# GpSimd masking of attention probabilities: each tile split into two column halves that start as soon as their exponential is ready

A Trainium2 kernel in raw Bass, reviewed for correctness before it was run.

## The reference

~~~python
import numpy as np
import jax
import jax.numpy as jnp
def _softmax(x, axis=-1):
    return jax.nn.softmax(x, axis=axis)
def _gelu(x):
    return jax.nn.gelu(x, approximate=True)
def _silu(x):
    return jax.nn.silu(x)
def _sigmoid(x):
    return jax.nn.sigmoid(x)
def _layernorm(x, axis=-1, eps=1e-05):
    m = jnp.mean(x, axis=axis, keepdims=True)
    v = jnp.var(x, axis=axis, keepdims=True)
    return (x - m) / jnp.sqrt(v + eps)
def _scatter_add(tgt, idx, src, axis=0):
    return tgt.at[idx].add(src)
def _segment_sum(src, seg, n):
    return jax.ops.segment_sum(src, seg, n)
kernel_name = 'mk_adj_seq_d4_adj_r2_c84df9'
def setup_inputs(seed: int=0):
    np.random.seed(seed)
    _w = jnp.asarray
    def _rec_inputs():
        import jax
        import jax.numpy as jnp
        _gk = jax.random.key(seed)
        x = 7.22e-05 + 1 * jax.random.normal(jax.random.fold_in(_gk, 1), (8, 1024, 256), jnp.float32)
        _a = jax.random.bernoulli(jax.random.fold_in(_gk, 2), 0.0078125, (8, 1024, 1024))
        _a = jnp.logical_or(_a, jnp.eye(1024, dtype=bool))
        _af = _a.astype(jnp.float32)
        adj = _af
        return (x, adj)
    x, adj = _rec_inputs()
    def _L0_gnn_setup():
        import jax, jax.numpy as jnp
        import numpy as np
        BS, N, H = (8, 1024, 256)
        NEG_INF = -1000000000.0
        LEAKY_SLOPE = 0.01
        key = jax.random.key(seed)
        ks = jax.random.split(key, 8)
        feats = jax.random.normal(ks[0], (BS, N, H), dtype=jnp.float32)
        adj = jax.random.randint(ks[1], (BS, N, N), 0, 2).astype(jnp.float32)
        adj = jnp.maximum(adj, jnp.eye(N, dtype=jnp.float32)[None])
        s = 1.0 / np.sqrt(H)
        return {'feats': feats, 'adj_mat': adj, 'fc_w': jax.random.normal(ks[2], (H, H), dtype=jnp.float32) * s, 'fc_b': jax.random.normal(ks[3], (H,), dtype=jnp.float32) * s, 'q_w': jax.random.normal(ks[4], (1, H), dtype=jnp.float32) * s, 'q_b': jax.random.normal(ks[5], (1,), dtype=jnp.float32) * s, 'k_w': jax.random.normal(ks[6], (1, H), dtype=jnp.float32) * s, 'k_b': jax.random.normal(ks[7], (1,), dtype=jnp.float32) * s}
    _L0_gnn_all = _L0_gnn_setup()
    _L0_gnn_in = {k: v for k, v in _L0_gnn_all.items() if k in ('fc_w', 'fc_b', 'q_w', 'q_b', 'k_w', 'k_b')}
    del _L0_gnn_all
    def _L1_gnn_setup():
        import jax, jax.numpy as jnp
        import numpy as np
        import math
        EMBED = 256
        DFF = 256
        B, N = (8, 1024)
        key = jax.random.key(seed)
        ks = jax.random.split(key, 8)
        node_fts = jax.random.normal(ks[0], (B, N, EMBED), dtype=jnp.float32)
        rel_edges = jax.random.randint(ks[1], (B, N, N), 0, 2).astype(jnp.float32)
        s = 1.0 / math.sqrt(EMBED)
        Wq = jax.random.normal(ks[2], (EMBED, DFF), dtype=jnp.float32) * s
        bq = jnp.zeros((DFF,), dtype=jnp.float32)
        Wk = jax.random.normal(ks[3], (EMBED, DFF), dtype=jnp.float32) * s
        bk = jnp.zeros((DFF,), dtype=jnp.float32)
        Wc = jax.random.normal(ks[4], (EMBED, EMBED), dtype=jnp.float32) * s
        gamma = jnp.ones((EMBED,), dtype=jnp.float32)
        beta = jnp.zeros((EMBED,), dtype=jnp.float32)
        return {'node_fts': node_fts, 'rel_edges': rel_edges, 'Wq': Wq, 'bq': bq, 'Wk': Wk, 'bk': bk, 'Wc': Wc, 'gamma': gamma, 'beta': beta}
    _L1_gnn_all = _L1_gnn_setup()
    _L1_gnn_in = {k: v for k, v in _L1_gnn_all.items() if k in ('Wq', 'bq', 'Wk', 'bk', 'Wc', 'gamma', 'beta')}
    del _L1_gnn_all
    def _L2_gnn_setup():
        import jax, jax.numpy as jnp
        import numpy as np
        B, N, D, H = (8, 512, 256, 8)
        DK = D // H
        LN_EPS = 1e-05
        ADJ_MIN = 1e-08
        def _layer_norm(x, gamma, beta):
            mu = jnp.mean(x, axis=-1, keepdims=True)
            var = jnp.mean(jnp.square(x - mu), axis=-1, keepdims=True)
            return (x - mu) * jax.lax.rsqrt(var + LN_EPS) * gamma + beta
        key = jax.random.key(seed)
        ks = jax.random.split(key, 12)
        x = jax.random.normal(ks[0], (B, N, D), dtype=jnp.float32)
        adj = jax.random.uniform(ks[1], (B, N, N), dtype=jnp.float32)
        adj = adj / jnp.sum(adj, axis=-1, keepdims=True)
        s = 1.0 / np.sqrt(D)
        Wq = jax.random.normal(ks[2], (D, D), dtype=jnp.float32) * s
        bq = jnp.zeros((D,), dtype=jnp.float32)
        Wk = jax.random.normal(ks[3], (D, D), dtype=jnp.float32) * s
        bk = jnp.zeros((D,), dtype=jnp.float32)
        Wv = jax.random.normal(ks[4], (D, D), dtype=jnp.float32) * s
        bv = jnp.zeros((D,), dtype=jnp.float32)
        Wo = jax.random.normal(ks[5], (D, D), dtype=jnp.float32) * s
        bo = jnp.zeros((D,), dtype=jnp.float32)
        gamma = jnp.ones((D,), dtype=jnp.float32)
        beta = jnp.zeros((D,), dtype=jnp.float32)
        return {'x': x, 'adj': adj, 'Wq': Wq, 'bq': bq, 'Wk': Wk, 'bk': bk, 'Wv': Wv, 'bv': bv, 'Wo': Wo, 'bo': bo, 'gamma': gamma, 'beta': beta}
    _L2_gnn_all = _L2_gnn_setup()
    _L2_gnn_in = {k: v for k, v in _L2_gnn_all.items() if k in ('Wq', 'bq', 'Wk', 'bk', 'Wv', 'bv', 'Wo', 'bo', 'gamma', 'beta')}
    del _L2_gnn_all
    def _L3_gnn_setup():
        import jax, jax.numpy as jnp
        import numpy as np
        import math
        D_MODEL = 256
        NHEAD = 8
        HEAD_DIM = D_MODEL // NHEAD
        LN_EPS = 1e-05
        def _layernorm(x, g, b):
            mu = jnp.mean(x, axis=-1, keepdims=True)
            var = jnp.mean(jnp.square(x - mu), axis=-1, keepdims=True)
            return (x - mu) * jax.lax.rsqrt(var + LN_EPS) * g + b
        key = jax.random.key(seed)
        ks = jax.random.split(key, 12)
        B, N, D = (4, 1024, D_MODEL)
        s = 1.0 / math.sqrt(D)
        inp = {'hidden': jax.random.normal(ks[0], (B, N, D), jnp.float32), 'adjacency': (jax.random.uniform(ks[1], (B, N, N)) > 0.98).astype(jnp.float32), 'Wq': jax.random.normal(ks[2], (D, D), jnp.float32) * s, 'bq': jnp.zeros((D,), jnp.float32), 'Wk': jax.random.normal(ks[3], (D, D), jnp.float32) * s, 'bk': jnp.zeros((D,), jnp.float32), 'Wv': jax.random.normal(ks[4], (D, D), jnp.float32) * s, 'bv': jnp.zeros((D,), jnp.float32), 'Wo': jax.random.normal(ks[5], (D, D), jnp.float32) * s, 'bo': jnp.zeros((D,), jnp.float32), 'g1': jnp.ones((D,), jnp.float32), 'b1': jnp.zeros((D,), jnp.float32), 'g2': jnp.ones((D,), jnp.float32), 'b2': jnp.zeros((D,), jnp.float32), 'Wf1': jax.random.normal(ks[6], (D, 4 * D), jnp.float32) * s, 'bf1': jnp.zeros((4 * D,), jnp.float32), 'Wf2': jax.random.normal(ks[7], (4 * D, D), jnp.float32) * (1.0 / math.sqrt(4 * D)), 'bf2': jnp.zeros((D,), jnp.float32)}
        return inp
    _L3_gnn_all = _L3_gnn_setup()
    _L3_gnn_in = {k: v for k, v in _L3_gnn_all.items() if k in ('Wq', 'bq', 'Wk', 'bk', 'Wv', 'bv', 'Wo', 'bo', 'g1', 'b1', 'g2', 'b2', 'Wf1', 'bf1', 'Wf2', 'bf2')}
    del _L3_gnn_all
    return {'x': x, 'adj': adj, 'L0_gnn_fc_w': _L0_gnn_in['fc_w'], 'L0_gnn_fc_b': _L0_gnn_in['fc_b'], 'L0_gnn_q_w': _L0_gnn_in['q_w'], 'L0_gnn_q_b': _L0_gnn_in['q_b'], 'L0_gnn_k_w': _L0_gnn_in['k_w'], 'L0_gnn_k_b': _L0_gnn_in['k_b'], 'L1_gnn_Wq': _L1_gnn_in['Wq'], 'L1_gnn_bq': _L1_gnn_in['bq'], 'L1_gnn_Wk': _L1_gnn_in['Wk'], 'L1_gnn_bk': _L1_gnn_in['bk'], 'L1_gnn_Wc': _L1_gnn_in['Wc'], 'L1_gnn_gamma': _L1_gnn_in['gamma'], 'L1_gnn_beta': _L1_gnn_in['beta'], 'L2_gnn_Wq': _L2_gnn_in['Wq'], 'L2_gnn_bq': _L2_gnn_in['bq'], 'L2_gnn_Wk': _L2_gnn_in['Wk'], 'L2_gnn_bk': _L2_gnn_in['bk'], 'L2_gnn_Wv': _L2_gnn_in['Wv'], 'L2_gnn_bv': _L2_gnn_in['bv'], 'L2_gnn_Wo': _L2_gnn_in['Wo'], 'L2_gnn_bo': _L2_gnn_in['bo'], 'L2_gnn_gamma': _L2_gnn_in['gamma'], 'L2_gnn_beta': _L2_gnn_in['beta'], 'L3_gnn_Wq': _L3_gnn_in['Wq'], 'L3_gnn_bq': _L3_gnn_in['bq'], 'L3_gnn_Wk': _L3_gnn_in['Wk'], 'L3_gnn_bk': _L3_gnn_in['bk'], 'L3_gnn_Wv': _L3_gnn_in['Wv'], 'L3_gnn_bv': _L3_gnn_in['bv'], 'L3_gnn_Wo': _L3_gnn_in['Wo'], 'L3_gnn_bo': _L3_gnn_in['bo'], 'L3_gnn_g1': _L3_gnn_in['g1'], 'L3_gnn_b1': _L3_gnn_in['b1'], 'L3_gnn_g2': _L3_gnn_in['g2'], 'L3_gnn_b2': _L3_gnn_in['b2'], 'L3_gnn_Wf1': _L3_gnn_in['Wf1'], 'L3_gnn_bf1': _L3_gnn_in['bf1'], 'L3_gnn_Wf2': _L3_gnn_in['Wf2'], 'L3_gnn_bf2': _L3_gnn_in['bf2']}
def reference(x, adj, L0_gnn_fc_w, L0_gnn_fc_b, L0_gnn_q_w, L0_gnn_q_b, L0_gnn_k_w, L0_gnn_k_b, L1_gnn_Wq, L1_gnn_bq, L1_gnn_Wk, L1_gnn_bk, L1_gnn_Wc, L1_gnn_gamma, L1_gnn_beta, L2_gnn_Wq, L2_gnn_bq, L2_gnn_Wk, L2_gnn_bk, L2_gnn_Wv, L2_gnn_bv, L2_gnn_Wo, L2_gnn_bo, L2_gnn_gamma, L2_gnn_beta, L3_gnn_Wq, L3_gnn_bq, L3_gnn_Wk, L3_gnn_bk, L3_gnn_Wv, L3_gnn_bv, L3_gnn_Wo, L3_gnn_bo, L3_gnn_g1, L3_gnn_b1, L3_gnn_g2, L3_gnn_b2, L3_gnn_Wf1, L3_gnn_bf1, L3_gnn_Wf2, L3_gnn_bf2):
    import jax
    import jax.numpy as jnp
    def _L0_gnn_ref(feats, adj_mat, fc_w, fc_b, q_w, q_b, k_w, k_b):
        import jax, jax.numpy as jnp
        import numpy as np
        BS, N, H = (8, 1024, 256)
        NEG_INF = -1000000000.0
        LEAKY_SLOPE = 0.01
        feat_proj = jnp.einsum('bnh,oh->bno', feats, fc_w) + fc_b
        q = jnp.einsum('bnh,oh->bno', feat_proj, q_w) + q_b
        k = jnp.einsum('bnh,oh->bno', feat_proj, k_w) + k_b
        logits = q + jnp.swapaxes(k, 2, 1)
        masked = logits + (1.0 - adj_mat) * NEG_INF
        masked = jnp.where(masked >= 0, masked, LEAKY_SLOPE * masked)
        atten = jax.nn.softmax(masked, axis=-1)
        out = jnp.einsum('bnm,bmh->bnh', atten, feat_proj)
        return out + feats
    def _L1_gnn_ref(node_fts, rel_edges, Wq, bq, Wk, bk, Wc, gamma, beta):
        import jax, jax.numpy as jnp
        import numpy as np
        import math
        EMBED = 256
        DFF = 256
        B, N = (8, 1024)
        denom = math.sqrt(DFF)
        q = node_fts @ Wq + bq
        k = node_fts @ Wk + bk
        scores = jnp.einsum('bod,bid->boi', q, k) / denom
        mask = rel_edges == 0
        scores = jnp.where(mask, -1e+18, scores)
        attn = jax.nn.softmax(scores, axis=2)
        attn = jnp.where(mask, 0.0, attn)
        ctx = jnp.einsum('boi,bie->boe', attn, node_fts) @ Wc
        x = node_fts + ctx
        mu = jnp.mean(x, axis=-1, keepdims=True)
        var = jnp.mean(jnp.square(x - mu), axis=-1, keepdims=True)
        out = (x - mu) * jax.lax.rsqrt(var + 1e-05) * gamma + beta
        return out
    def _L2_gnn_ref(x, adj, Wq, bq, Wk, bk, Wv, bv, Wo, bo, gamma, beta):
        import jax, jax.numpy as jnp
        import numpy as np
        B, N, D, H = (8, 512, 256, 8)
        DK = D // H
        LN_EPS = 1e-05
        ADJ_MIN = 1e-08
        def _layer_norm(x, gamma, beta):
            mu = jnp.mean(x, axis=-1, keepdims=True)
            var = jnp.mean(jnp.square(x - mu), axis=-1, keepdims=True)
            return (x - mu) * jax.lax.rsqrt(var + LN_EPS) * gamma + beta
        b, n, d = x.shape
        q = (x @ Wq.T + bq).reshape(b, n, H, DK).transpose(0, 2, 1, 3)
        k = (x @ Wk.T + bk).reshape(b, n, H, DK).transpose(0, 2, 1, 3)
        v = (x @ Wv.T + bv).reshape(b, n, H, DK).transpose(0, 2, 1, 3)
        logits = jnp.einsum('bhqd,bhkd->bhqk', q, k) / np.sqrt(DK)
        logits = logits + jnp.log(jnp.clip(adj, ADJ_MIN, None))[:, None, :, :]
        attn = jax.nn.softmax(logits, axis=-1)
        out = jnp.einsum('bhqk,bhkd->bhqd', attn, v)
        out = out.transpose(0, 2, 1, 3).reshape(b, n, d)
        out = out @ Wo.T + bo
        return _layer_norm(x + out, gamma, beta)
    def _L3_gnn_ref(hidden, adjacency, Wq, bq, Wk, bk, Wv, bv, Wo, bo, g1, b1, g2, b2, Wf1, bf1, Wf2, bf2):
        import jax, jax.numpy as jnp
        import numpy as np
        import math
        D_MODEL = 256
        NHEAD = 8
        HEAD_DIM = D_MODEL // NHEAD
        LN_EPS = 1e-05
        def _layernorm(x, g, b):
            mu = jnp.mean(x, axis=-1, keepdims=True)
            var = jnp.mean(jnp.square(x - mu), axis=-1, keepdims=True)
            return (x - mu) * jax.lax.rsqrt(var + LN_EPS) * g + b
        B, N, D = hidden.shape
        H, Hd = (NHEAD, HEAD_DIM)
        normed = _layernorm(hidden, g1, b1)
        q = (normed @ Wq + bq).reshape(B, N, H, Hd).transpose(0, 2, 1, 3)
        k = (normed @ Wk + bk).reshape(B, N, H, Hd).transpose(0, 2, 1, 3)
        v = (normed @ Wv + bv).reshape(B, N, H, Hd).transpose(0, 2, 1, 3)
        logits = jnp.einsum('bhnd,bhmd->bhnm', q, k) / math.sqrt(Hd)
        adj = adjacency[:, None, :, :]
        logits = logits + (2.0 * adj - 1.0)
        weights = jax.nn.softmax(logits, axis=-1)
        weights = weights * (0.25 + 0.75 * adj)
        weights = weights / jnp.maximum(weights.sum(axis=-1, keepdims=True), 1e-06)
        attended = jnp.einsum('bhnm,bhmd->bhnd', weights, v)
        attended = attended.transpose(0, 2, 1, 3).reshape(B, N, D)
        hidden = hidden + attended @ Wo + bo
        h2 = _layernorm(hidden, g2, b2)
        ff = jax.nn.gelu(h2 @ Wf1 + bf1, approximate=False) @ Wf2 + bf2
        return hidden + ff
    x = _L0_gnn_ref(x, adj, L0_gnn_fc_w, L0_gnn_fc_b, L0_gnn_q_w, L0_gnn_q_b, L0_gnn_k_w, L0_gnn_k_b)
    x = _L1_gnn_ref(x, adj, L1_gnn_Wq, L1_gnn_bq, L1_gnn_Wk, L1_gnn_bk, L1_gnn_Wc, L1_gnn_gamma, L1_gnn_beta)
    x = _L2_gnn_ref(x, adj, L2_gnn_Wq, L2_gnn_bq, L2_gnn_Wk, L2_gnn_bk, L2_gnn_Wv, L2_gnn_bv, L2_gnn_Wo, L2_gnn_bo, L2_gnn_gamma, L2_gnn_beta)
    x = _L3_gnn_ref(x, adj, L3_gnn_Wq, L3_gnn_bq, L3_gnn_Wk, L3_gnn_bk, L3_gnn_Wv, L3_gnn_bv, L3_gnn_Wo, L3_gnn_bo, L3_gnn_g1, L3_gnn_b1, L3_gnn_g2, L3_gnn_b2, L3_gnn_Wf1, L3_gnn_bf1, L3_gnn_Wf2, L3_gnn_bf2)
    return x
_drawn_inputs = setup_inputs
def setup_inputs(seed=0):
    import zlib
    import numpy as np
    out = dict(_drawn_inputs(seed))
    spreads = {'L1_gnn_bq': (0.0, 0.1),
     'L1_gnn_bk': (0.0, 0.8),
     'L1_gnn_gamma': (1.0, 0.2),
     'L1_gnn_beta': (0.0, 0.1),
     'L2_gnn_bq': (0.0, 0.1),
     'L2_gnn_bk': (0.0, 0.8),
     'L2_gnn_bv': (0.0, 0.1),
     'L2_gnn_bo': (0.0, 0.1),
     'L2_gnn_gamma': (1.0, 0.2),
     'L2_gnn_beta': (0.0, 0.1),
     'L3_gnn_bq': (0.0, 0.676),
     'L3_gnn_bk': (0.0, 0.8),
     'L3_gnn_bv': (0.0, 0.1),
     'L3_gnn_bo': (0.0, 0.1),
     'L3_gnn_g1': (1.0, 0.2),
     'L3_gnn_b1': (0.0, 0.1),
     'L3_gnn_g2': (1.0, 0.2),
     'L3_gnn_b2': (0.0, 0.1),
     'L3_gnn_bf1': (0.0, 0.1),
     'L3_gnn_bf2': (0.0, 0.1)}
    factors = {}
    for name, (base, spread) in spreads.items():
        noise = np.random.default_rng([zlib.crc32(name.encode()), seed]).standard_normal(out[name].shape)
        drawn = base * np.exp(spread * noise) if base else spread * noise
        out[name] = jnp.asarray(drawn.astype(out[name].dtype))
    for name, factor in factors.items():
        out[name] = (out[name] * factor).astype(out[name].dtype)
    return out
~~~

## The kernel before

This version passed the check below.

Parts that the change does not touch are left out, as marked.

~~~python
from contextlib import ExitStack
import concourse.bass as bass
from concourse import mybir
F32 = mybir.dt.float32
BF16 = mybir.dt.bfloat16
ACT = mybir.ActivationFunctionType
ALU = mybir.AluOpType
AX = mybir.AxisListType
P = 128
N = 1024
D = 256
T = N // P
C = D // P
HALF = 512
H = 8
DK = D // H
FF = 4 * D
F = FF // P
AUG = 3 * DK + 1
LAG = 3
RING = 4
POOL_TILES = (0, 2, 3, 5, 7)
DVE_TILES = tuple(t for t in range(T) if t not in POOL_TILES)
EARLY_EXPS = (1, 2, 5, 6)
EARLY_MASKS = (3, 4, 6, 7)
EPS = 1e-5
AUG_DMAS = 6
AUG_COUNT = 16 * 2 * AUG_DMAS
LOWEST = -3.0e38
LINEAR = [
# ... lines 31 to 40 left out
PART_UNITS = [(0, 0, 0), (0, 1, 0), (0, 0, 1), (0, 1, 1), (1, 0, 0), (1, 0, 1), (1, 1, 0), (1, 1, 1)]
UPPER = ("proj0", "q2.1", "k2.1", "v2", "q3.1", "k3.1", "v3")
UNITS = [(name, i, owners[i % len(owners)]) for name, units, owners in LINEAR for i in units]
PLACE = {(name, i): at for at, (name, i, _) in enumerate(UNITS)}
N_LIN = len(UNITS)
N_ACT = sum(o == "A" for _, _, o in UNITS)
N_DVE = N_LIN - N_ACT
LIN_BANKS = 4
def bank_of(name, i):
    return PLACE[(name, i)] % LIN_BANKS + (LIN_BANKS if name in UPPER else 0)
CONSTS = 8
NORM_ORDER = [(0, 0, 0), (0, 1, 0), (0, 2, 0), (0, 0, 1), (0, 1, 1), (0, 3, 0), (0, 2, 1), (0, 3, 1),
              *((1, i, 1) for i in range(4))]
SCALED_AFTER = {(1, 0): 0, (2, 0): 1, (0, 1): 2, (2, 1): 3}
NORMS = T + len(NORM_ORDER)
DVE_STEPS = 127
DVE_STEPS_START = 10
START = 3
# ... lines 59 to 62 left out
def build(nc, a, out):
    B = out.shape[0]
    with ExitStack() as ctx:
        def sb(name, shape, dt=F32):
            return ctx.enter_context(nc.sbuf_tensor(name, shape, dt))
        def sem(name):
            return ctx.enter_context(nc.semaphore(name))
        ps = ctx.enter_context(nc.psum_tensor("ps", [P, 8, HALF], F32))
# ... lines 71 to 212 left out
        per_graph = [(x_loaded, 16), (ones_loaded, 16), (lin_done, PLACE[("x_t", 0)]),
                     (act_emptied, emptied_before("x_t", 0)[0]), (x_biased, 1), (dve_emptied, N_DVE),
                     (dve_step, DVE_STEPS - DVE_STEPS_START), (hi_ready, 8 * C), (nat_done, 2 * H * T),
                     (max_done, 2 * H * T), (st_done, 2 * H * 2 * T), (exp_done, 2 * H * 2 * T),
                     (masked_dve, 2 * H * len(DVE_TILES)), (masked_pool, 2 * H * len(POOL_TILES)),
                     (pv_done, 2 * H * T), (o_normal, 6), (inverted, 4), (residual, 3), (ff2_done, 4), (ff2_emptied, 4), (stored, 64)]
        per_graph += [(s, 32) for s in mask_loaded] + [(s, AUG_COUNT) for s in aug_loaded]
# ... lines 220 to 226 left out
        def norm_count(b, layer, i, k):
            return b * NORMS + T + NORM_ORDER.index((layer, i, k)) + 1
        def att(b, layer, h, per, c):
            pair, k = h
            return (b * (2 * H) + pair * 2) * per + (layer * H + k) * per + c
        FIRST = (0, 0)
# ... lines 233 to 235 left out
        def rows_moved(b, layer, h, i):
            return att(b, layer, h, 32, -32 * i)
        def max_rows_in(b, layer, h, i):
            return att(b, layer, h, 8, -8 * i)
        def number(head):
            pair, k = head
# ... lines 242 to 260 left out
        def _(sp):
# ... lines 262 to 270 left out
            def load_adjacency(at, t):
                sp.dma_start(mask[:, t, :], a["adj"][at, t * P:(t + 1) * P, :]).then_inc(mask_loaded[t], 16)
            load(fcw, tiled("L0_gnn_fc_w"), True)
            for key, name in (("q_w", "L0_gnn_q_w"), ("k_w", "L0_gnn_k_w"), ("fc_b", "L0_gnn_fc_b"),
# ... lines 275 to 301 left out
            def graph(b, last):
                for t in range(T):
                    sp.wait_ge(mask_used, b * T + t + 1)
                    sp.dma_start(mask[:, t, :], a["adj_t"][b - 1, t * P:(t + 1) * P, :]).then_inc(mask_loaded[t], 16)
                load_x(b - 1 if last else b)
                sp.wait_ge(y_ready, b * T + T)
                sp.dma_start(k_aug[AUG - 1:AUG, :, :], minus_one[:, :]).then_inc(ones_loaded, 16)
                for layer in range(2):
                    def max_row(h):
                        if h >= 2:
                            sp.wait_ge(max_row_in[h % 2], max_rows_in(b, layer, (0, h), h % 2))
                            sp.sem_inc(passed, 1)
                        sp.wait_ge(rows_taken, att(b, layer, (0, h), 1, 1))
                        sp.dma_start(q_aug[AUG - 1:AUG, h, :], max_rows[h % 2][:, :]).then_inc(max_row_in[h % 2], 16)
                    for g in range(C):
# ... lines 317 to 329 left out
                    for h in range(H):
                        if h + 2 < H:
                            max_row(h + 2)
                        sp.wait_ge(o_out, att(b, layer, (0, h), 1, 1))
                        r, g = DK * (h % 4), h // 4
                        for c in range(2):
                            cut = slice(c * HALF, (c + 1) * HALF)
                            for dst, at in ((o_t, 2 * DK * c), (sums_t, 2 * DK * c + DK)):
                                sp.dma_start(dst[r:r + DK, g, cut], o_raw[h % 2][at:at + DK, :])\
                                  .then_inc(o_moved[h % 2], 16)
                if not last:
# ... lines 341 to 351 left out
        def _(pe):
# ... lines 353 to 396 left out
            def features_by(name, i, weight, half, m):
                bank = free_bank(name, i)
                for c in range(C):
                    last = nc.tensor.matmul(ps[:, bank, :], weight[:, c, m * P:(m + 1) * P],
                                            y_t[:, c, half * HALF:(half + 1) * HALF],
                                            start=(c == 0), stop=(c == C - 1))
                last.then_inc(lin_done, 1)
# ... lines 404 to 419 left out
            def attend(b, layer, t):
                base = b * 2 * T + layer * T
                if t < T:
# ... lines 423 to 425 left out
                    for k in range(T):
                        last = nc.tensor.transpose(flat[:, 4 * HALF + k * P:4 * HALF + (k + 1) * P],
                                                   scores[:, t % 3, k * P:(k + 1) * P], ident[:, :])
                    last.then_inc(t_done, 1)
# ... lines 430 to 438 left out
            def head(b, layer, h, i, scores_two_ahead, first=False):
                for t in range(T):
                    rows_now = t == 2 and (scores_two_ahead or i == 0)
                    if rows_now:
                        pe.wait_ge(exp_done, att(b, layer, h, 2 * T, 2 * t))
                        rows_of_maxima(b, layer, ahead(h), 1 - i)
                    if scores_two_ahead:
# ... lines 446 to 448 left out
                    for c in range(2):
                        if c == 1 and rows_now:
                            pe.wait_ge(rows_taken, att(b, layer, ahead(h), 1, 1))
                        if c == 1 and first and t == 0:
                            pe.wait_ge(rows_taken, att(b, layer, h, 1, 1))
                        pe.wait_ge(exp_done, att(b, layer, h, 2 * T, 2 * t + c - 1))
                        for m in range(2):
                            last = nc.tensor.matmul(ps[64 * m:64 * m + 64, 4 + c, :],
                                                    k_aug[0:AUG, number(h), t * P + 64 * m:t * P + 64 * m + 64],
                                                    q_aug[0:AUG, number(h), c * HALF:(c + 1) * HALF],
                                                    start=True, stop=True)
                        last.then_inc(st_done, 1)
# ... lines 461 to 464 left out
            def scores_for_maximum(b, layer, h, t, wait=True):
                if wait:
                    pe.wait_ge(max_done, att(b, layer, h, T, t - 1))
                for c in range(2):
                    for m in range(2):
                        last = nc.tensor.matmul(ps[64 * m:64 * m + 64, 2 * (t % 2) + c, :],
                                                q_aug[0:AUG - 1, number(h), t * P + 64 * m:t * P + 64 * m + 64],
                                                k_aug[0:AUG - 1, number(h), c * HALF:(c + 1) * HALF],
                                                start=True, stop=True)
                last.then_inc(nat_done, 1)
            def rows_of_maxima(b, layer, h, i):
                pe.wait_ge(max_cast, att(b, layer, h, 1, 1))
                nc.tensor.transpose(ps[0:T, 5, 0:P // 2].bitcast(BF16), row_max_bf[i][:, :],
                                    ident_bf[:, :]).then_inc(rows_done, 1)
            def with_values(b, layer, h, i, t):
                if t in DVE_TILES:
                    pe.wait_ge(masked_dve, att(b, layer, h, len(DVE_TILES), DVE_TILES.index(t) + 1))
                else:
                    pe.wait_ge(masked_pool, att(b, layer, h, len(POOL_TILES), POOL_TILES.index(t) + 1))
                if t == 0:
                    pe.wait_ge(v_ready, att(b, layer, h, 1, 1))
                    pe.wait_ge(o_out, att(b, layer, h, 1, -1))
                for c in range(2):
                    last = nc.tensor.matmul(ps[64 * c:64 * c + 64, 6 + i, :], v_head[i][:, t, :],
                                            probs[:, t % RING, c * HALF:(c + 1) * HALF],
                                            start=(t == 0), stop=(t == T - 1))
                last.then_inc(pv_done, 1)
# ... lines 492 to 521 left out
            def next_keys(b):
# ... lines 523 to 527 left out
                for i in range(2):
                    bank = free_bank("key0", i)
                    for c in range(C):
                        last = nc.tensor.matmul(ps[:, bank, :], key_w[:, c, :], x_t[:, c, i * HALF:(i + 1) * HALF],
                                                start=(c == 0), stop=(c == C - 1))
                    last.then_inc(lin_done, 1)
# ... lines 534 to 540 left out
            def whole(b, final):
# ... lines 542 to 555 left out
                for t in range(T + 2):
                    if t < T:
                        if t >= 2:
                            pe.wait_ge(s_ready, b * 2 * T + T + t - 1)
                        for n in range(2):
                            for c in range(C):
                                last = nc.tensor.matmul(ps[:, 2 * (t % 2) + n, :], q_t[:, c, t * P:(t + 1) * P],
                                                        y_t[:, c, n * HALF:(n + 1) * HALF],
                                                        start=(c == 0), stop=(c == C - 1))
                        last.then_inc(s_done, 1)
# ... lines 566 to 572 left out
                for layer, (group, ready, base) in enumerate(((y, y_ready, b * T), (x_hat, normal, b * 2 * T))):
# ... lines 574 to 587 left out
                    if layer == 0:
                        pe.wait_ge(max_done, att(b, 0, (0, H), T, 0))
                        next_keys(b)
                    output_products(b, layer, "o" + n)
# ... lines 592 to 631 left out
        def _(act):
# ... lines 633 to 639 left out
            def empty_turn(b, name, half):
                dst = y_t[:, 0, half * HALF:(half + 1) * HALF]
                if name == "y2_t":
                    empty_copy(b, name, 2 * half, dst)
# ... lines 644 to 651 left out
            def adjacency_exp(b, t):
                if t >= 2:
                    act.wait_ge(g3_ready, b * T + t - 1)
                nc.scalar.activation(mask_exp[:, t % 2, :], mask[:, t, :], ACT.Exp, bias=minus_ones[:, 0:1],
                                     scale=2.0).then_inc(e_ready, 1)
            def head(b, layer, h, i, first=False, final=False, exps=()):
                for t in range(T):
                    if t == 2 and not final:
                        take_rows(b, layer, ahead(h), 1 - i)
                    for c in range(2):
                        act.wait_ge(st_done, att(b, layer, h, 2 * T, 2 * t + c + 1))
                        if c == 0:
                            act.wait_ge(pv_done, att(b, layer, h, T, t - RING + 1))
                        nc.scalar.activation(probs[:, t % RING, c * HALF:(c + 1) * HALF], ps[:, 4 + c, :], ACT.Exp,
                                             scale=DK ** -0.5).then_inc(exp_done, 1)
                    if t == LAG and not first:
                        take_sums(b, layer, ahead(h, -1), 1 - i)
                    if t in exps:
                        adjacency_exp(b, exps.index(t))
            def take_rows(b, layer, h, i):
                act.wait_ge(rows_done, att(b, layer, h, 1, 1))
                act.wait_ge(max_row_in[i], max_rows_in(b, layer, h, i))
                nc.scalar.copy(max_rows[i][:, :], ps[0:T, 5, 0:P // 2].bitcast(BF16)).then_inc(rows_taken, 1)
            def take_sums(b, layer, h, i):
                act.wait_ge(pv_done, att(b, layer, h, T, T))
                act.wait_ge(o_moved[i], rows_moved(b, layer, h, i))
                nc.scalar.copy(o_raw[i][:, :], ps[:, 6 + i, :]).then_inc(o_out, 1)
# ... lines 679 to 692 left out
            def next_keys(b):
                for i in range(4):
                    empty_copy(b, "x_t", i, x_t[:, i % 2, i // 2 * HALF:(i // 2 + 1) * HALF])
                for i in range(2):
                    empty(b, "key0", i, key_row[:, i * HALF:(i + 1) * HALF], bias=qk_const[:, 1:2])
            def next_values(b, tiles):
                for t in tiles:
# ... lines 700 to 704 left out
            def whole(b, final):
                copy_probs(b, 0, 0)
                layer0(b, range(START, T + 2))
                for half in range(2):
                    empty_copy(b, "y1_t", 2 * half, y_t[:, 0, half * HALF:(half + 1) * HALF])
                for i in range(0, 4, 2):
                    empty(b, "q1", i, q_t[:, i // 2, 0:HALF], bias=cols["bq1"][:, i // 2:i // 2 + 1])
                for i in range(0, 4, 2):
                    empty_copy(b, "v1", i, values[:, 2 * i:2 * i + 2, :].rearrange("p t d -> p (t d)"))
# ... lines 714 to 721 left out
                for layer in range(2):
# ... lines 723 to 725 left out
                    for u, (g, q_or_k, half) in enumerate(PART_UNITS):
# ... lines 727 to 729 left out
                        wait_lin(act, b, f"{name}.{g}", half)
                        nc.scalar.activation(parts[g][:, 2 * q_or_k, half * HALF:(half + 1) * HALF],
                                             ps[:, bank_of(f"{name}.{g}", half), :], ACT.Identity,
                                             bias=cols["b" + name][:, g:g + 1]).then_inc(hi_ready, 1)
# ... lines 734 to 764 left out
                for i in range(2 * F):
                    half, f = i // F, i % F
                    if i == F:
                        empty_turn(b, "h_t", 1)
                    empty(b, "ff1", i, hidden[f // 4][:, f % 4, half * HALF:(half + 1) * HALF], ACT.Gelu,
                          bias=bf1[:, f:f + 1])
                if not final:
# ... lines 772 to 783 left out
        def _(dve):
# ... lines 785 to 797 left out
            def empty_turn(name, half):
                dst = y_t[:, 1, half * HALF:(half + 1) * HALF]
                if name == "y2_t":
                    nc.vector.tensor_copy(dst, unit(name, 2 * half + 1)).then_inc(dve_emptied, 1)
                else:
                    k = {"y3_t": "1", "h_t": "2"}[name]
                    nc.vector.tensor_scalar(dst, unit(name, 2 * half + 1), cols["g" + k][:, 1:2],
                                            cols["b" + k][:, 1:2], ALU.mult, ALU.add).then_inc(dve_emptied, 1)
            def copy_probs(b, layer, t):
                base = b * 2 * T + layer * T
# ... lines 808 to 811 left out
            def variances(tiles, negate=False):
# ... lines 813 to 821 left out
                if negate:
                    nc.vector.tensor_scalar(neg_mean[:, tiles[0]:tiles[-1] + 1], mean_var[:, tiles[0]:tiles[-1] + 1, 0],
                                            -1.0, None, ALU.mult)
                nc.vector.tensor_scalar(var_eps[:, tiles[0]:tiles[-1] + 1], mean_var[:, tiles[0]:tiles[-1] + 1, 1],
                                        EPS, None, ALU.add).then_inc(var_ready, 1)
            def normalize(tiles, dst, behind):
                dve.wait_ge(rstd_ready, graph[0] * NORMS + norms[0] - behind + 1)
                for t in tiles:
                    last = nc.vector.tensor_scalar(dst[:, t, :], y[:, t, :], mean_var[:, t, 0:1], rstd[:, t:t + 1],
                                                   ALU.subtract, ALU.mult)
                then(last)
            def heads_moved(b, layer, g):
                for i in range(2):
                    dve.wait_ge(o_moved[i], rows_moved(b, layer, (0, 4 * g + 4 + i), i))
            def invert_sums(g, cut):
                return nc.vector.reciprocal(sums_t[:, g, cut], sums_t[:, g, cut])
            def make_mask3(b, t):
                dve.wait_ge(e_ready, b * T + t + 1)
                if t in DVE_TILES:
                    dve.wait_ge(masked_dve, att(b, 0, (0, H - 1), len(DVE_TILES), DVE_TILES.index(t) + 1))
                else:
                    dve.wait_ge(masked_pool, att(b, 0, (0, H - 1), len(POOL_TILES), POOL_TILES.index(t) + 1))
                nc.vector.scalar_tensor_tensor(mask[:, t, :], mask[:, t, :], 1.0 / 3.0, mask_exp[:, t % 2, :],
                                               ALU.add, ALU.mult).then_inc(g3_ready, 1)
            def head(b, layer, h, i, maxima_two_ahead, spare=None):
                for t in range(T):
                    if maxima_two_ahead:
                        maximum(b, layer, ahead(h, 2), i, t)
                    if t in DVE_TILES:
                        dve.wait_ge(exp_done, att(b, layer, h, 2 * T, 2 * t + 2))
                        p = probs[:, t % RING, :]
                        nc.vector.tensor_tensor(p, p, mask[:, t, :], ALU.mult).then_inc(masked_dve, 1)
                    if spare is not None:
                        spare(t)
                if maxima_two_ahead:
                    cast_maxima(b, layer, ahead(h, 2), i)
            def maximum(b, layer, h, i, t):
                dve.wait_ge(nat_done, att(b, layer, h, T, t + 1))
                nc.vector.tensor_reduce(row_max[i][:, t:t + 1], flat[:, (t % 2) * N:(t % 2 + 1) * N], AX.X, ALU.max)\
                  .then_inc(max_done, 1)
            def cast_maxima(b, layer, h, i):
                dve.wait_ge(max_done, att(b, layer, h, T, T))
                nc.vector.tensor_copy(row_max_bf[i][:, :], row_max[i][:, :]).then_inc(max_cast, 1)
            nc.vector.memset(ones[:, :], 1.0).then_inc(setup_dve, 1)
# ... lines 866 to 873 left out
            for i, key in enumerate(("fc_b", "bv2", "bv3")):
                for c in range(C):
                    nc.vector.tensor_scalar(bias_rep[:, i, c, :], ones[:, :], cols[key][:, c:c + 1], None, ALU.mult)\
                      .then_inc(setup_dve, 1)
            dve.wait_ge(setup_mm, 1)
            for c in range(C):
                nc.vector.tensor_scalar(key_w[:, c, :], ones[:, :], ps[:, 0, c:c + 1], None, ALU.mult)\
                  .then_inc(setup_dve, 1)
            nc.vector.tensor_copy(query_w, ps[:, 1, 0:C]).then_inc(setup_dve, 1)
# ... lines 883 to 889 left out
            def layer0(b, steps):
                for t in steps:
                    if t < T:
# ... lines 893 to 898 left out
                        then(nc.vector.scalar_tensor_tensor(top[:, t:t + 1], top2[:, t:t + 1], 0.01, top2[:, t:t + 1],
                                                            ALU.mult, ALU.max))
                        nc.vector.tensor_scalar(neg_top[:, t:t + 1], top[:, t:t + 1], -1.0, None, ALU.mult)\
                          .then_inc(s_ready, 1)
                    if 0 < t <= T:
# ... lines 904 to 910 left out
                    if t > 2:
# ... lines 912 to 917 left out
                        nc.vector.scalar_tensor_tensor(y[:, u, :], ps[:, 6 + u % 2, 0:D], rden[:, u:u + 1],
                                                       x_in[:, u, :], ALU.mult, ALU.add).then_inc(av_taken, 1)
            def start(b, before):
                wait_all_emptied(dve, before, "proj0", T)
                then(nc.vector.tensor_scalar(slack_q[:, :], q_n[:, :], 0.01, None, ALU.mult))
                layer0(b, range(START))
            def whole(b, final):
# ... lines 925 to 928 left out
                for half in range(2):
                    nc.vector.tensor_copy(y_t[:, 1, half * HALF:(half + 1) * HALF], unit("y1_t", 2 * half + 1))\
                      .then_inc(dve_emptied, 1)
                for i in (1, 3):
                    nc.vector.tensor_scalar(q_t[:, i // 2, HALF:N], unit("q1", i), cols["bq1"][:, i // 2:i // 2 + 1],
                                            None, ALU.add).then_inc(dve_emptied, 1)
                for i in (1, 3):
                    nc.vector.tensor_copy(values[:, 2 * i:2 * i + 2, :].rearrange("p t d -> p (t d)"), unit("v1", i))\
                      .then_inc(dve_emptied, 1)
                for t in range(T + 3):
                    if t < T:
                        s = scores[:, t % 3, :]
                        if t >= 3:
                            dve.wait_ge(t_done, b * 2 * T + T + t - 2)
                        nc.vector.tensor_scalar(s, mask[:, t, :], 0.0, -1e18 * D ** 0.5, ALU.is_equal, ALU.mult)\
                          .then_inc(mask_used, 1)
                        then(nc.vector.tensor_tensor_reduce(product, y[:, t, :], row_w[:, :], 1.0, 0.0,
                                                            ALU.mult, ALU.add, row_n[:, t:t + 1]))
                        then(nc.vector.tensor_tensor(row_k[:, t:t + 1], row_n[:, t:t + 1], row_const[:, :], ALU.add))
                        dve.wait_ge(mask_used, b * T + t + 1)
# ... lines 949 to 954 left out
                        then(nc.vector.tensor_tensor(lowered[:, t:t + 1], row_k[:, t:t + 1], lifted[:, t:t + 1],
                                                     ALU.subtract))
                        nc.vector.tensor_scalar(neg_top[:, t:t + 1], lowered[:, t:t + 1], D ** -0.5, None, ALU.mult)\
                          .then_inc(s_ready, 1)
                    if 0 < t <= T:
                        copy_probs(b, 1, t - 1)
                    if 1 < t <= T + 1:
# ... lines 962 to 965 left out
                        then(nc.vector.reciprocal(rden[:, u:u + 1], denom[:, u:u + 1]))
                        then(nc.vector.tensor_tensor(rden2[:, u:u + 1], rden[:, u:u + 1], some[:, u:u + 1], ALU.mult))
                        nc.vector.scalar_tensor_tensor(y[:, u, :], ps[:, 6 + u % 2, 0:D], rden2[:, u:u + 1],
                                                       y[:, u, :], ALU.mult, ALU.add).then_inc(av_taken, 1)
                        dve.wait_ge(av_taken, b * 2 * T + T + u + 1)
                        variances(range(u, u + 1))
                    if t > 2:
                        u = t - 3
                        normalize(range(u, u + 1), y, 2 if u < T - 1 else 1)
                        then(nc.vector.tensor_tensor(y[:, u, :], y[:, u, :], rows["gamma1"][:, :], ALU.mult))
                        nc.vector.tensor_tensor(y[:, u, :], y[:, u, :], rows["beta1"][:, :], ALU.add).then_inc(y_ready, 1)
                for layer in range(2):
                    n = "23"[layer]
                    for u, (g, q_or_k, half) in enumerate(PART_UNITS):
                        if u == 2:
                            empty_turn("y" + n + "_t", 1)
                        name = "qk"[q_or_k] + n
                        cut = slice(half * HALF, (half + 1) * HALF)
                        dve.wait_ge(hi_ready, b * 8 * C + layer * 4 * C + u + 1)
                        nc.vector.scalar_tensor_tensor(parts[g][:, 2 * q_or_k + 1, cut], unit(f"{name}.{g}", half),
                                                       cols["b" + name][:, g:g + 1], parts[g][:, 2 * q_or_k, cut],
                                                       ALU.add, ALU.subtract).then_inc(dve_emptied, 1)
                        t = u
                        if layer == 0:
                            dve.wait_ge(mask_loaded[t], b * 32 + 32)
                            nc.vector.tensor_scalar(mask[:, t, :], mask[:, t, :], 1e-8, None, ALU.max)\
                              .then_inc(g_ready, 1)
                        elif t < 2:
# ... lines 994 to 1006 left out
                    def invert_quarter(t):
                        if t % 2:
                            quarter = invert_sums(0, slice(t // 2 * D, (t // 2 + 1) * D))
                            if t == T - 1:
                                then(quarter)
# ... lines 1012 to 1015 left out
                    head(b, layer, (0, H - 2), 0, False, invert_quarter)
                    nc.vector.tensor_tensor(o_t[:, 0, :], o_t[:, 0, :], sums_t[:, 0, :], ALU.mult)\
                      .then_inc(o_normal, 1)
                    head(b, layer, (0, H - 1), 1, False, make_early_mask if layer == 0 else None)
# ... lines 1020 to 1023 left out
                    for half in range(2):
                        invert_sums(1, slice(half * HALF, (half + 1) * HALF)).then_inc(inverted, 1)
                    dve.wait_ge(residual, b * 3 + layer + 1)
                    for at, i, k in NORM_ORDER:
# ... lines 1028 to 1039 left out
                        if layer == 0 and (i, k) in SCALED_AFTER:
                            u = SCALED_AFTER[(i, k)]
                            part = y[:, 2 * u:2 * u + 2, :]
                            dve.wait_ge(normal_y, b * 4 + u + 1)
                            nc.vector.tensor_tensor(part, part, row("gamma2", 2), ALU.mult).then_inc(scaled, 1)
                for half in range(2):
                    empty_turn("h_t", half)
                if not final:
                    start((b, 1), b)
                dve.wait_ge(residual, b * 3 + 3)
                for i in range(4):
                    dve.wait_ge(ff2_done, b * 4 + i + 1)
                    nc.vector.tensor_tensor(y[:, 2 * i:2 * i + 2, :], ps[:, 4 + i, :].rearrange("p (t d) -> p t d", t=2),
                                            y[:, 2 * i:2 * i + 2, :], ALU.add).then_inc(ff2_emptied, 1)
                assert final or steps[0] == DVE_STEPS, steps[0]
            start(1, 0)
            assert steps[0] == DVE_STEPS, steps[0]
            dve.wait_ge(weights_in, 16 * len(weight_dmas))
            for f in range(C):
                nc.vector.tensor_scalar(bk1_rep[:, f, :], ones[:, :], cols["bk1"][:, f:f + 1], None, ALU.mult)\
                  .then_inc(fold_rep, 1)
            dve.wait_ge(fold_mm, 1)
            for d in range(C):
                nc.vector.tensor_copy(w["q1"][:, d, :], ps[:, d, 0:D]).then_inc(folded, 1)
            nc.vector.tensor_copy(cols["bq1"][:, :], ps[:, 2, 0:C]).then_inc(folded, 1)
            nc.vector.tensor_copy(row_w[:, :], ps[:, 3, 0:D]).then_inc(folded, 1)
            nc.vector.tensor_copy(row_const[:, :], ps[:, 3, D:D + 1]).then_inc(folded, 1)
            dve.wait_ge(folded, C + 3)
            with dve.Fori(1, B) as b:
                whole(b, False)
            whole(B, True)
        @block.gpsimd
        def _(pool):
            for s, per in per_graph:
                pool.sem_inc(s, per)
            nc.gpsimd.memset(ident[:, :], 0.0).then_inc(ident_made, 1)
            nc.gpsimd.memset(ident_bf[:, :], 0.0).then_inc(ident_made, 1)
            pool.wait_ge(ident_made, 2)
            for m in (ident, ident_bf):
                nc.gpsimd.affine_select(out=m[:, :], in_=m[:, :], compare_op=ALU.not_equal, fill=1.0, base=0,
                                        pattern=[[-1, P]], channel_multiplier=1).then_inc(const_made, 1)
            def copy_values(b, layer, h, i):
                pool.wait_ge(pv_done, att(b, layer, h, T, -T))
                pool.sem_inc(passed, 1)
                nc.gpsimd.tensor_copy(v_head[i][:, :, 0:DK], values[:, :, bass.ds(number(h) * DK, DK)]).then_inc(v_ready, 1)
            def head(b, layer, h, i, last=False):
                for t in POOL_TILES:
                    pool.wait_ge(exp_done, att(b, layer, h, 2 * T, 2 * t + 2))
                    p = probs[:, t % RING, :]
                    nc.gpsimd.tensor_tensor(p, p, mask[:, t, :], ALU.mult).then_inc(masked_pool, 1)
                    if t == POOL_TILES[1] and not last:
                        copy_values(b, layer, ahead(h), 1 - i)
            pool.wait_ge(const_made, CONSTS)
            norms = [0]
            def inverse_deviation(b, tiles):
                norms[0] += 1
                pool.wait_ge(var_ready, b * NORMS + norms[0])
                cut = slice(tiles[0], tiles[-1] + 1)
                power = nc.gpsimd.tensor_tensor(rstd[:, cut], var_eps[:, cut], minus_half[:, cut], ALU.pow)
                if norms[0] <= T:
                    power.then_inc(rstd_ready, 1)
                else:
                    power.then_inc(power_done, 1)
                    pool.wait_ge(power_done, b * len(NORM_ORDER) + norms[0] - T)
                    nc.gpsimd.tensor_tensor(shift[:, cut], neg_mean[:, cut], rstd[:, cut], ALU.mult)\
                      .then_inc(rstd_ready, 1)
            def penalties(b, tiles):
                for t in tiles:
                    pool.wait_ge(mask_loaded[t], times(b, 32) + 16)
                    if t >= 3:
                        pool.wait_ge(t_done, times(b, 2 * T) + t - 2)
                    elif t == 0:
                        pool.wait_ge(pv_done, times(b, 2 * H * T))
                    pool.sem_inc(passed, 1)
                    nc.gpsimd.tensor_scalar(scores[:, t % 3, :], mask[:, t, :], -1.0, 1e9, ALU.add, ALU.mult)\
                      .then_inc(pen_ready, 1)
            def add_bias(b, before):
                wait_lin(pool, before, "x_t", 3)
                nc.gpsimd.tensor_tensor(x_in[:, :, :], x_in[:, :, :],
                                        rows["fc_b"][:, :].rearrange("p (a d) -> p a d", a=1)
                                        .broadcast_to([P, T, D]), ALU.add).then_inc(x_biased, 1)
            def whole(b, final):
                norms[0] = 0
                penalties(b, range(3, T))
                for t in range(T):
                    inverse_deviation(b, range(t, t + 1))
                for layer in range(2):
                    wait_all_emptied(pool, b, ("v2", "v3")[layer], 4)
                    copy_values(b, layer, FIRST, 0)
                    nc.gpsimd.tensor_tensor(y[:, :, :], y[:, :, :],
                                            rows[("bo2", "bo3")[layer]][:, :].rearrange("p (a d) -> p a d", a=1)
                                            .broadcast_to([P, T, D]), ALU.add).then_inc(residual, 1)
                    if layer == 0:
                        pool.wait_ge(g_ready, b * T + T)
                    for h in range(2):
                        head(b, layer, (0, h), h)
                    with pool.Fori(1, H // 2 - 1) as pair:
                        for i in range(2):
                            head(b, layer, (pair, i), i)
                    for h in range(H - 2, H):
                        head(b, layer, (0, h), h % 2, h == H - 1)
                    for half in range(2):
                        pool.wait_ge(inverted, b * 4 + layer * 2 + half + 1)
                        cut = slice(half * HALF, (half + 1) * HALF)
                        nc.gpsimd.tensor_tensor(o_t[:, 1, cut], o_t[:, 1, cut], sums_t[:, 1, cut], ALU.mult)\
                          .then_inc(o_normal, 1)
                    for at, i, k in NORM_ORDER:
                        if at == layer:
                            inverse_deviation(b, range(2 * i, 2 * i + 2))
                            if layer == 0 and (i, k) in SCALED_AFTER:
                                u = SCALED_AFTER[(i, k)]
                                part = y[:, 2 * u:2 * u + 2, :]
                                pool.wait_ge(scaled, b * 4 + u + 1)
                                nc.gpsimd.tensor_tensor(part, part,
                                                        rows["beta2"][:, :].rearrange("p (a d) -> p a d", a=1)
                                                        .broadcast_to([P, 2, D]), ALU.add).then_inc(shifted, 1)
                pool.wait_ge(normal, b * 2 * T + 2 * T)
                nc.gpsimd.tensor_tensor(y[:, :, :], y[:, :, :],
                                        rows["bf2"][:, :].rearrange("p (a d) -> p a d", a=1)
                                        .broadcast_to([P, T, D]), ALU.add).then_inc(residual, 1)
# ... lines 1160 to 1163 left out
            add_bias(1, 0)
            pool.wait_ge(weights_in, 16 * len(weight_dmas))
            with pool.Fori(1, B) as b:
                whole(b, False)
            whole(B, True)
LAYOUTS = {"L0_fc_wT": "L0_gnn_fc_w", "L2_WqT": "L2_gnn_Wq", "L2_WkT": "L2_gnn_Wk", "L2_WvT": "L2_gnn_Wv",
           "L2_WoT": "L2_gnn_Wo", "L1_WqT": "L1_gnn_Wq", "L1_WkT": "L1_gnn_Wk"}
COLUMNS = ("L0_gnn_q_w", "L0_gnn_k_w", "L0_gnn_fc_b", "L1_gnn_bq", "L1_gnn_bk", "L2_gnn_bq", "L2_gnn_bk", "L2_gnn_bv",
           "L3_gnn_bq", "L3_gnn_bk", "L3_gnn_bv", "L3_gnn_g1", "L3_gnn_b1", "L3_gnn_g2", "L3_gnn_b2", "L3_gnn_bf1")
UNUSED = ("L1_gnn_Wq", "L1_gnn_Wk", "L2_gnn_Wq", "L2_gnn_Wk", "L2_gnn_Wv", "L2_gnn_Wo", *(n for n in COLUMNS if n != "L0_gnn_fc_b"))
def kernel(**inputs):
# ... lines 1175 to 1186 left out
    aps = {name: nc.dram_tensor(f"in_{name}", x.shape, mybir.dt.from_np(x.dtype), kind="ExternalInput").ap()
           for name, x in arrays.items()}
    shape = arrays["x"].shape
    result = nc.dram_tensor("result", shape, F32, kind="ExternalOutput").ap()
# ... lines 1191 to 1194 left out
~~~

## The change

The GpSimd share of the probability masking used to wait until ScalarE had written both 512-column halves of a tile and then multiplied the whole 1024-column tile by the mask. The new loop waits for each half's exponential separately and multiplies that half at once, so that GpSimd starts one exponential earlier. The completion count `masked_pool` stays at one per tile, carried by the second half, so TensorE's waits need no change. The copy of the next head's values into `v_head` keeps its place after the second GpSimd tile.

~~~diff
--- before.py
+++ after.py
@@ -1083,11 +1083,14 @@
                 pool.sem_inc(passed, 1)
                 nc.gpsimd.tensor_copy(v_head[i][:, :, 0:DK], values[:, :, bass.ds(number(h) * DK, DK)]).then_inc(v_ready, 1)
             def head(b, layer, h, i, last=False):
                 for t in POOL_TILES:
-                    pool.wait_ge(exp_done, att(b, layer, h, 2 * T, 2 * t + 2))
-                    p = probs[:, t % RING, :]
-                    nc.gpsimd.tensor_tensor(p, p, mask[:, t, :], ALU.mult).then_inc(masked_pool, 1)
+                    for c in range(2):
+                        cut = slice(c * HALF, (c + 1) * HALF)
+                        pool.wait_ge(exp_done, att(b, layer, h, 2 * T, 2 * t + c + 1))
+                        p = probs[:, t % RING, cut]
+                        last = nc.gpsimd.tensor_tensor(p, p, mask[:, t, cut], ALU.mult)
+                    last.then_inc(masked_pool, 1)
                     if t == POOL_TILES[1] and not last:
                         copy_values(b, layer, ahead(h), 1 - i)
             pool.wait_ge(const_made, CONSTS)
             norms = [0]
~~~

## The check

The check is the build for the chip, then a run in the instruction-level simulator with its race detector on. The run must end, and the outputs must be finite and agree with the reference within bounds. The ways it can end:

A. it passes
B. a data race: two accesses to the same memory (SBUF, PSUM or DRAM) that nothing orders, a PSUM bank conflict among them
C. a semaphore race: a wait that different increments can meet, or an increment or clear that is not ordered with a wait and can change what the wait sees
D. deadlock or hang: instructions wait on each other for ever, whether the build finds the cycle, the simulator stops, or the run times out
E. NaN or inf turns up in an output or on the way
F. wrong values: finite, but they differ from the reference by more than the check allows
G. a read of memory that was never written or still holds another tile's data, or an access out of bounds
H. the build refuses the kernel: no space, an operand or instruction that the hardware rules do not allow, or a check of the builder such as low-precision accumulation
I. the chip stops the program with an error

## The review, before the run

**Half waits on `exp_done`.** ScalarE increments `exp_done` once per half, in the order c = 0, 1. Half c of tile t is therefore increment 2t + c + 1 of the head. The new wait `att(b, layer, h, 2 * T, 2 * t + c + 1)` asks for 1, 2 for tile 0 and 5, 6 for tile 2. The last half asks for the old value 2t + 2. Safe.

**`probs`.** The two cuts are 0:512 and 512:1024, matching what ScalarE writes and what TensorE reads in `with_values`. ScalarE reuses a slot only after `pv_done` for the tile RING earlier, and TensorE counts that only after reading the masked tile. In-place elementwise work stays within each Q7 core's own partitions, and the halves are disjoint. Safe.

**`masked_pool`.** There is still one increment per tile, five per head, so `per_graph` and `POOL_TILES.index(t) + 1` still agree. The first half carries no increment and relies on the second to cover it. The Trainium skill's GPSIMD reference says a core begins its share of the next instruction only after finishing its share of the current one, and that completion needs all eight cores. The second half's completion therefore covers the first. The DVE code relies on the same pattern: `neg_mean` is written without an increment just before `var_ready`. A small doubt remains whether the race detector grants this to GpSimd.

**`mask`.** Layer 2 still waits for `g_ready` before the heads, and `make_mask3` still waits for `masked_pool` of the last head. Safe.

**The parameter `last` (least trust).** The signature is `def head(b, layer, h, i, last=False)`, where `last` means "final head of the layer, copy no further values". The new body assigns `last = nc.gpsimd.tensor_tensor(...)`, which rebinds that parameter. The guard below still reads `if t == POOL_TILES[1] and not last:`. By then `last` is an instruction object, which is true in Python unless its class says otherwise. `not last` is therefore False at t = 2 in every call, including those traced inside the `pair` loop. No `head` call emits `copy_values`.

**Counts on `v_ready`.** Each layer needs eight increments: one from `copy_values(b, layer, FIRST, 0)` and seven from heads 0 to 6. Only the first is now emitted. For the first graph (b = 1) and layer 0, head 0 waits for 16 + 1 = 17, which FIRST supplies if the semaphore is primed with one graph's worth. Head 1 waits for 18:

`pe.wait_ge(v_ready, att(b, layer, h, 1, 1))`

In the code shown, nothing but `copy_values` increments `v_ready`. The next call is the FIRST copy of the next layer, behind all the heads in GpSimd's program.

**Does anything break the wait?**
- TensorE stops at head 1, tile 0 of `with_values`, so `pv_done` stays at head 0's eight.
- ScalarE can fill head 1's tiles 0 to 3. Tile 4 needs `pv_done` at head 1's first tile (t − RING + 1 = 1), so it stops there.
- GpSimd masks head 1's tiles 0, 2 and 3, then waits at tile 5 for `exp_done` that never comes.
- VectorE masks tile 1 and waits on tile 4's exponentials.

All four engines are stuck, and GpSimd cannot reach another copy. TensorE never reads `v_head[1]`, because the wait comes before the matmul. Neither NaN nor stale values can appear first.

**Build.** `last` is a legal local, the slices are in bounds, and both operands remain in SBUF at the same start partition. Nothing here would be refused unless the builder itself looks for unsatisfiable waits, which is the same outcome.

Chances: A 2%, B 4%, C 1%, D 90%, E 0.5%, F 1%, G 1%, H 0.5%, I 0%.

Forecast: D

## The result

The version deadlocked.

~~~text
DeadlockException: Deadlock detected!
simulate(): machine quiescent with 7 timeline(s) still parked — deadlock:
  core 0 I-11676: parked on SemWait { wait: SyncWait { sync_type: semaphore, id: 149, ant_name: Some("nat_done"), wait_mode: sem_ge_reg, wait_value: None, wait_reg: Some("DVE_tmp_11673") }, receive_overhead_ns: 7 }
  core 0 I-11678: parked on DeviceAcquire { device: Engine { engine: DVE, component: WAIT_STAGE }, role: OTHER, parts: DeviceParts { mask: 65535, mode: 0 } }
  core 0 I-13983: parked on SemWait { wait: SyncWait { sync_type: semaphore, id: 157, ant_name: Some("exp_done"), wait_mode: sem_ge_reg, wait_value: None, wait_reg: Some("Pool_tmp_13980") }, receive_overhead_ns: 35 }
  core 0 I-13985: parked on DeviceAcquire { device: Engine { engine: Pool, component: WAIT_STAGE }, role: OTHER, parts: DeviceParts { mask: 65535, mode: 0 } }
  core 0 I-1969: parked on SemWait { wait: SyncWait { sync_type: semaphore, id: 160, ant_name: Some("v_ready"), wait_mode: sem_ge_reg, wait_value: None, wait_reg: Some("PE_tmp_1737") }, receive_overhead_ns: 12 }
  core 0 I-278: parked on SemWait { wait: SyncWait { sync_type: semaphore, id: 153, ant_name: Some("rows_taken"), wait_mode: sem_ge_reg, wait_value: None, wait_reg: Some("SP_tmp_275") }, receive_overhead_ns: 0 }
  core 0 I-8221: parked on SemWait { wait: SyncWait { sync_type: semaphore, id: 156, ant_name: Some("st_done"), wait_mode: sem_ge_reg, wait_value: None, wait_reg: Some("Activation_tmp_8217") }, receive_overhead_ns: 4 }
  Core 0: PE waits for PL, PL waits for ACT, ACT waits for PE.
  The program has branches, so an instruction said to be still to come may never run.
  Core 0: PE is stuck at I-1969 (EventSemaphore, just before kernel.py:488): v_ready (Sem160) is 17 and must be >= 18. PL I-13907 (TensorCopy, kernel.py:1084) adds 1 on each pass of its loop, and PL is stuck in that loop at I-13983; 3 more instructions would add to it.
  Core 0: PL is stuck at I-13983 (TensorTensor, kernel.py:1091): exp_done (Sem157) is 280 and must be >= 283. ACT I-8076 (Activation, kernel.py:665) adds 1 on each pass of its loop, and ACT is stuck in that loop at I-8221; 383 more instructions would add to it.
  Core 0: ACT is stuck at I-8221 (RegisterAlu, just before kernel.py:665): st_done (Sem156) is 280 and must be >= 281. PE I-1714 (Matmult, kernel.py:456) adds 1 on each pass of its loop, and PE is stuck in that loop at I-1969; 511 more instructions would add to it.
[cut]
~~~

## The repair

A later version passed the same check. Against the failing version:

~~~diff
--- before.py
+++ after.py
@@ -1082,20 +1082,20 @@
                 pool.wait_ge(pv_done, att(b, layer, h, T, -T))
                 pool.sem_inc(passed, 1)
                 nc.gpsimd.tensor_copy(v_head[i][:, :, 0:DK], values[:, :, bass.ds(number(h) * DK, DK)]).then_inc(v_ready, 1)
             def head(b, layer, h, i, last=False):
                 for t in POOL_TILES:
                     for c in range(2):
                         cut = slice(c * HALF, (c + 1) * HALF)
                         pool.wait_ge(exp_done, att(b, layer, h, 2 * T, 2 * t + c + 1))
                         p = probs[:, t % RING, cut]
-                        last = nc.gpsimd.tensor_tensor(p, p, mask[:, t, cut], ALU.mult)
-                    last.then_inc(masked_pool, 1)
+                        half = nc.gpsimd.tensor_tensor(p, p, mask[:, t, cut], ALU.mult)
+                    half.then_inc(masked_pool, 1)
                     if t == POOL_TILES[1] and not last:
                         copy_values(b, layer, ahead(h), 1 - i)
             pool.wait_ge(const_made, CONSTS)
             norms = [0]
             def inverse_deviation(b, tiles):
                 norms[0] += 1
                 pool.wait_ge(var_ready, b * NORMS + norms[0])
                 cut = slice(tiles[0], tiles[-1] + 1)
                 power = nc.gpsimd.tensor_tensor(rstd[:, cut], var_eps[:, cut], minus_half[:, cut], ALU.pow)
~~~

## Why

**The fault.** GpSimd's `head` takes a parameter named `last`, meaning "copy no further values": `def head(b, layer, h, i, last=False):`. The change assigns to that name inside the tile loop:

`last = nc.gpsimd.tensor_tensor(p, p, mask[:, t, cut], ALU.mult)`

The guard after it still reads the name as the flag: `if t == POOL_TILES[1] and not last:`. `POOL_TILES[1]` is 2, and by then `last` holds an instruction. The object counts as true, so `not last` is false in every call and no `head` call traces `copy_values`. The emitted instructions for masking are sound. What is missing is the copy of the next head's values and its increment of `v_ready`.

**Evidence that the copies are gone.** For `v_ready` the tool names one adder, the TensorCopy at kernel.py:1084, and says that "3 more instructions would add to it". That is four in all. The calls `copy_values(b, layer, FIRST, 0)` number exactly four: two layers in each of two traces of `whole`. Copies from `head` would have raised the count.

**The arithmetic.** The numbers fit the first graph, b = 1, layer 0, head 1.
- For `v_ready`, head 0 needs 16 + 0 + 1 = 17, which the FIRST copy supplies. Head 1 needs 16 + 1 + 1 = 18. The tool shows 17 against 18.
- For `exp_done` and `st_done`, head 1's base is 16·16 + 16 = 272. Both stand at 280, so tiles 0 to 3 are done.
- GpSimd wants `exp_done` at 283, which is 272 + 11: tile 5, half 0.
- ScalarE wants `st_done` at 281, which is 272 + 9: tile 4, half 0.

**Who waits for whom.** In TensorE's program the stuck `v_ready` wait belongs to tile 0 of `with_values` for head 1. Since `st_done` is 280, the scores of head 1's tile 4 lie after it. In ScalarE's program the exponential of tile 4 waits for those scores. In GpSimd's program the FIRST copy of layer 0 (I-13907) is behind it. It now stands at I-13983, and the next copy, layer 1's FIRST, lies after all of layer 0's heads. So TensorE waits for GpSimd, GpSimd for ScalarE, and ScalarE for TensorE. VectorE, parked on `nat_done`, and SP, parked on `rows_taken`, are held up as well but are not in the cycle the tool prints.

**The repair.** It renames the instruction variable to `half` in two lines: the assignment and `half.then_inc(masked_pool, 1)`. `last` is the flag again, so heads 0 to 6 of each layer copy values and `v_ready` gains eight per layer. This is a cure, because the missing instructions come back. The split into halves, the per-half `exp_done` waits and the single `masked_pool` increment per tile have nothing to do with the fault. The repaired version keeps all of them and passes, race detector included.

Lowering TensorE's `v_ready` waits to counts that are still reached would only have silenced them (not run). TensorE would then use `v_head[1]`, into which no traced copy puts head 1's values.

**Not settled.** The cut report does not give the counts on which VectorE and SP are parked. Nothing shows whether splitting the masking saves time.

## On a chip

The chip would hang as well: the increment of `v_ready` that TensorE needs lies in GpSimd's program behind a wait that depends on TensorE. This rests on the code and on the Trainium skill's "Debugging Trainium Hangs", which lists an unsatisfiable set of semaphore waits as a cause of hangs; no chip run is shown.

## The review in hindsight

The review named the cause and the right letter. The step that decided it was checking what else reads the assigned name: "The new body assigns `last = nc.gpsimd.tensor_tensor(...)`, which rebinds that parameter." It then counted `v_ready` to 17 against 18, the numbers the tool printed, and placed GpSimd at tile 5.

Two stopping points were wrong, without changing the outcome. The review wrote of ScalarE that "Tile 4 needs `pv_done` at head 1's first tile (t − RING + 1 = 1), so it stops there." In ScalarE's `head`, the wait on `st_done` comes before the one on `pv_done`, and the tool shows it stopped on `st_done`, because TensorE had not issued tile 4's scores.

It also wrote that VectorE "waits on tile 4's exponentials". The report has VectorE parked on `nat_done`. In VectorE's `head`, `maximum` comes before the masking whenever `maxima_two_ahead` is set, so that wait can be reached first.

## What to carry to other kernels

When an edit adds a local variable to a function that builds a kernel, check that its name is not already a parameter or flag read later in the same function. A rebound flag can drop whole instructions while the kernel still traces and builds without an error. After such an edit, count the increments of every semaphore that a conditional branch in the function feeds, not only those on the edited lines. In a deadlock report, compare the number of instructions still able to add to the semaphore with the number the source should emit.
